# A change to a kernel

A Trainium2 kernel in raw Bass. Each change is traced through the code before it is run; then its result is given, and at the end why.

## The inputs

From the reference program:

~~~python
kernel_name = 'mk_conv_preact_d4_conv_nchw32_r4_824ed0'
~~~

The reference program's inputs, by name, type and shape:

~~~text
x: float32 [16, 32, 64, 64]
L0_conv_weights_r: float32 [4, 32, 32, 8, 16]
L0_conv_weights_i: float32 [4, 32, 32, 8, 16]
L1_conv_gain: float32 [1, 6]
L2_conv_weight: float32 [32, 32, 5, 5]
L3_conv_weights: float32 [32, 32, 64, 64]
~~~

## The kernel

This version passes the check below. Parts that the changes do not touch are left out, as marked.

~~~python
from contextlib import ExitStack
import numpy as np
import concourse.bass as bass
from concourse import mybir
F32 = mybir.dt.float32
F16 = mybir.dt.float16
I32 = mybir.dt.int32
ALU = mybir.AluOpType
ACT = mybir.ActivationFunctionType
AX = mybir.AxisListType
B, C, N = 16, 32, 64
P = 128
Q = B * C // P
IB = P // C
PIX = N * N
CH = 512
NCH = PIX // CH
ROWS = CH // N
SLOT = N // 2
KT = 16
# ... lines 21 to 25 left out
KX = sum(len(b) for b in L0_BLOCKS)
SLOT_AT = [[8 * (f // 2) + 2 * k + f % 2 for k in range(4)] for f in range(SLOT // 4)]
PS = 8
# ... lines 29 to 34 left out
START = 32
# ... lines 36 to 45 left out
    fw = np.stack([np.cos(ang * np.outer(n, kt)), -np.sin(ang * np.outer(n, kt))], 1)
# ... lines 47 to 55 left out
    fw = np.stack([np.cos(ang * np.outer(n, s)), -np.sin(ang * np.outer(n, s))], 1)
# ... lines 57 to 64 left out
    f0 = np.zeros((N, 2, N, 2))
# ... lines 66 to 80 left out
    th = 2 * np.pi / PS * (np.outer(y, y) + np.outer(x, x))
# ... lines 82 to 109 left out
        high = out[k].astype(np.float16)
# ... lines 111 to 118 left out
    th = 2 * np.pi / N * np.outer(a, b)
# ... lines 120 to 122 left out
class Program:
    def __init__(self, nc, ctx, ins, out):
        self.nc, self.ins, self.out, self.names = nc, ins, out, set()
        self.ctx = ctx
        self.X = self.sb(ctx, "X", [P, Q, PIX])
        self.ident = self.sb(ctx, "ident", [P, P])
# ... lines 129 to 135 left out
        self.rstd = self.sb(ctx, "rstd", [P, Q])
        self.shift = self.sb(ctx, "shift", [P, Q])
        self.eps = self.sb(ctx, "eps", [P, 2])
        self.banks = ctx.enter_context(nc.psum_tensor("bank", [P, 8, CH], F32))
        self.psum = [self.banks[:, i] for i in range(8)]
# ... lines 141 to 145 left out
    def sb(self, ctx, name, shape, dt=F32):
        return ctx.enter_context(self.nc.sbuf_tensor(name, shape, dt))
    def sem(self, name):
        assert name not in self.names
        self.names.add(name)
        return self.ctx.enter_context(self.nc.semaphore(name))
    def keep_warm(self, pe, n):
        for _ in range(n):
# ... lines 154 to 158 left out
        at = (NCH + 2) * q
# ... lines 160 to 168 left out
        summed, read, deviation, done = (self.sem(f"{name}_{x}") for x in ("sum", "var", "dev", "norm"))
# ... lines 170 to 173 left out
            def _(sp):
                for t, n in loads:
                    sp.dma_start(t[:], self.ins[n]).then_inc(const, 16)
                for to, of in copies:
                    sp.dma_start(to, of).then_inc(const, 16)
                if loads or copies:
                    sp.wait_ge(const, 16 * (len(loads) + len(copies)))
            @block.tensor
            def _(pe):
                pe.matmul(sm[:, 0:2 * Q], self.pair[:], self.st[:].rearrange("p q t -> p (q t)"),
                          start=True, stop=True).then_inc(summed, 1)
            @block.scalar
            def _(act):
                act.wait_ge(read, 4)
                act.activation(self.sd[:], self.var[:], ACT.Sqrt, bias=self.eps[:, 0:1]).then_inc(deviation, 1)
# ... lines 189 to 202 left out
    def normalise(self, act, dst, q, c, ready, patches=False):
        to, of = dst[:, c * CH:(c + 1) * CH], self.X[:, q, c * CH:(c + 1) * CH]
        if patches:
            to = to.rearrange("p (a y x) -> p a y x", a=PS, x=PS)
            of = of.rearrange("p (y a x) -> p a y x", y=PS, x=PS)
        act.activation(to, of, ACT.Identity,
                       scale=self.rstd[:, bass.ds(q, 1)], bias=self.shift[:, bass.ds(q, 1)]).then_inc(ready, 1)
def kernel_spectra_stage(pr, loads, filt):
    nc, ps = pr.nc, pr.psum
# ... lines 212 to 215 left out
    turned, rows_read = pr.sem("ks_turned"), pr.sem("ks_rows_read")
    made, made_read = pr.sem("ks_made"), pr.sem("ks_made_read")
    stored, step, eps = pr.kf_stored, pr.sem("ks_step"), pr.sem("ks_eps")
    x_groups = pr.ins["x"].rearrange("(q b) c h w -> q (b c) (h w)", b=IB)
    with ExitStack() as ctx:
        spec = [pr.sb(ctx, f"ks_spec{p}", [P, QUADS, 2, IB, N]) for p in range(2)]
        src = [pr.sb(ctx, f"ks_src{p}", [P, C // 2, 2, P]) for p in range(2)]
        rows = [pr.sb(ctx, f"ks_rows{p}", [P, 2, 2 * SLOT, C]) for p in range(2)]
        fw = pr.sb(ctx, "ks_fw", [P, N])
        fh, fh0 = (pr.sb(ctx, f"ks_{n}", [P, 2, P]) for n in ("fh", "fh0"))
        with nc.Block() as block:
            @block.sync
            def _(sp):
# ... lines 229 to 238 left out
                with sp.Fori(0, Q - 1) as i:
                    sp.dma_start(pr.X[:, i, :], x_groups[i]).then_inc(x_loaded, 16)
                    for p in range(2):
                        sp.wait_ge(turned, START + 8 * i + 4 * p + 4)
                        load(2 * i + p + 2, p)
                sp.dma_start(pr.X[:, Q - 1, :], x_groups[Q - 1]).then_inc(x_loaded, 16)
# ... lines 245 to 249 left out
            def _(pe):
                def transform_rows(n, p, m, nth):
                    for g in range(2):
                        if m == 0:
                            pe.wait_ge(loaded[p][g], 16 * nth + 16)
                        pe.wait_ge(rows_read, START + 8 * n + 4 * m + 2 * g - 2)
# ... lines 256 to 260 left out
                        last.then_inc(turned, 1)
                def transform_columns(n, p, u):
                    if u == 0:
                        pe.wait_ge(rows_read, START + 8 * n + 8)
                    pe.wait_ge(made_read, START + 4 * n + u - 1)
                    banks = [ps[4 + 2 * (u % 2) + j] for j in range(2)]
                    def product(f, m, j, part, slots, mats):
                        half, at = slice(j * N, (j + 1) * N), SLOT * part + 4 * f
                        to = (f % 2 * 2 + m) * P
                        return pe.matmul(banks[j][0:slots * C, to:to + P],
                                         rows[p][half, m, at:at + slots].rearrange("p s c -> p (s c)"), mats[half, part],
                                         start=part == 0, stop=part == 1)
# ... lines 273 to 278 left out
                    last.then_inc(made, 1)
# ... lines 280 to 286 left out
                pe.sem_inc(turned, START)
                pe.sem_inc(made, START)
# ... lines 289 to 299 left out
            def _(dve):
# ... lines 301 to 303 left out
                dve.sem_inc(rows_read, START)
                with dve.Fori(0, tiles // 2) as i:
                    for p in range(2):
                        n = 2 * i + p
                        for m in range(2):
# ... lines 309 to 313 left out
                            if m == 0:
                                dve.wait_ge(made, START + 4 * n - 4)
                            for g in range(2):
                                dve.wait_ge(turned, START + 4 * n + 2 * m + g + 1)
                                for r in range(2):
                                    dve.tensor_copy(rows[p][:, m, :, C // 2 * g + r:C // 2 * (g + 1):2],
                                                    ps[2 * g + r][:].rearrange("p (c n) -> p n c", n=N)
                                                    ).then_inc(rows_read, 1)
# ... lines 322 to 324 left out
            def _(act):
                act.sem_inc(made_read, START)
                for p in range(2):
                    act.sem_inc(stored[p], START)
                with act.Fori(0, tiles // 2) as i:
                    for p in range(2):
                        n = 2 * i + p
                        act.wait_ge(stored[p], START + 32 * i)
                        for u in range(4):
                            act.wait_ge(made, START + 4 * n + u + 1)
                            for j in range(2):
                                c = act.copy(spec[p][:, 2 * u:2 * u + 2, :, j:IB:2].rearrange("p f t m k -> p f m t k"),
                                             ps[4 + 2 * (u % 2) + j][:].rearrange("p (f m t k) -> p f m t k", f=2, m=2, t=2))
                            c.then_inc(made_read, 1)
                        act.wait_ge(made_read, START + 4 * n + 4)
                        for part in range(2):
# ... lines 341 to 511 stand in the diff
        with nc.Block() as block:
            @block.sync
            def _(sp):
                for p in range(2):
                    sp.wait_ge(pr.kf_stored[p], START + 16 * (C // IB))
                for w in range(4):
                    for part, n in enumerate(("L0_conv_weights_r", "L0_conv_weights_i")):
                        to = (w % 2 * 2 + part) * C
                        sp.dma_start(wb[to:to + C, w // 2].rearrange("p o x y -> p (o x y)"),
                                     pr.ins[n][w].rearrange("i o x y -> i (o x y)")).then_inc(w_loaded, 16)
                for q in range(Q - 1):
                    sp.wait_ge(negated, S * q + S)
                    for part in range(2):
                        for k in range(4):
                            sp.dma_start(pr.xf[q, part, :, S * k:S * k + S].rearrange("c k n -> c (k n)"),
                                         xm[q % 2][k * C:(k + 1) * C, part].rearrange("p s k r b -> p (s k r b)")
                                         ).then_inc(moved[q % 2], 16)
                    sp.wait_ge(moved[q % 2], 128 * (q // 2) + 128)
                    for w in range(4):
                        for part in range(2):
                            to = (w % 2 * 2 + part) * C
                            n = len(L0_BLOCKS[w])
                            sp.dma_start(xb[to:to + C, w // 2, q, :, 0:n].rearrange("c k x r b -> c k (x r b)"),
# ... lines 535 to 537 left out
            def _(pe):
                filt.spread_largest(pe)
                fwd.products(pe)
            def last_group(eng, copy, blocks):
                eng.wait_ge(negated, S * Q)
                for w in blocks:
                    n = len(L0_BLOCKS[w])
                    for part in range(2):
                        to = (w % 2 * 2 + part) * C
                        for k in range(4):
                            copy(xb[to:to + C, w // 2, Q - 1, S * k:S * k + S, 0:n].rearrange(
                                "c s x r b -> c s (x r b)"),
                                xm[(Q - 1) % 2][k * C:(k + 1) * C, part, :, L0_OFF[w]:L0_OFF[w] + n].rearrange(
# ... lines 551 to 566 stand in the diff
                filt.find_power(dve)
                fwd.low_parts(dve)
# ... lines 569 to 580 stand in the diff
    used = [len(b) for b in L0_BLOCKS]
    PAIR = 4 * K2
    seq = pr.sem("m0_seq")
    with ExitStack() as ctx:
        scaled = pr.sb(ctx, "c2_scaled", [P, C, KS * KS])
        parts = [pr.sb(ctx, f"c2_part{i}", [P, C, KS * KS], F16) for i in range(2)]
        with nc.Block() as block:
            @block.tensor
            def _(pe):
                pe.wait_ge(w_loaded, 16 * 8)
                pe.wait_ge(xb_loaded, 16 * 8 * (Q - 1))
                for t in range(KT // 4):
                    for n in range(PAIR):
                        for w in range(4):
# ... lines 595 to 598 left out
                            at = slice(w % 2 * 2 * C, (w % 2 + 1) * 2 * C)
# ... lines 600 to 604 left out
            def copy_out(copy, t, bank):
                for kt in (2 * bank, 2 * bank + 1):
                    for w in range(4):
                        copy(y[kt % 4 * C:(kt % 4 + 1) * C, t, L0_OFF[w]:L0_OFF[w] + used[w]].rearrange(
                            "p x r b -> p (x r b)"),
                            ps[bank][w * C:(w + 1) * C, kt % 2 * CH // 2:kt % 2 * CH // 2 + used[w] * 2 * B])
            @block.vector
            def _(dve):
                filt.lay_out(dve, scaled, parts, seq)
                for p in range(2):
                    dve.wait_ge(pr.kf_stored[p], START + 16 * (C // IB))
                for t in range(KT // 4):
                    dve.wait_ge(mixed, t + 1)
                    copy_out(dve.tensor_copy, t, 2 * t)
            @block.scalar
            def _(act):
                for p in range(2):
                    act.wait_ge(pr.kf_stored[p], START + 16 * (C // IB))
                for t in range(KT // 4):
                    act.wait_ge(mixed, t + 1)
                    copy_out(act.copy, t, 2 * t + 1)
            @block.gpsimd
            def _(pool):
                for p in range(2):
                    pool.wait_ge(pr.kf_stored[p], START + 16 * (C // IB))
                pool.memset(y[:, :, KX:].rearrange("p s x r b -> p s (x r b)"), 0.0)
def inverse_stage(pr, name, y, slots, modes, mats, rows4, loads, copies):
    nc, ps = pr.nc, pr.psum
# ... lines 633 to 635 left out
    AHEAD = 3
    per = CH // (rows4 * N)
    staged, turned, turned_read = (pr.sem(f"{name}_{n}") for n in ("staged", "turned", "turned_read"))
    made, made_read, turned2, turned2_read = (pr.sem(f"{name}_{n}") for n in
                                              ("made", "made_read", "turned2", "turned2_read"))
    pixels, added, step, next_const = (pr.sem(f"{name}_{n}") for n in ("pixels", "added", "step", "next_const"))
    padded = pr.sem(f"{name}_padded")
    with ExitStack() as ctx:
        yq = pr.sb(ctx, f"{name}_yq", [P, SG, modes, 2, IB])
        cols = pr.sb(ctx, f"{name}_cols", [P, slots, IB, C])
        rows = pr.sb(ctx, f"{name}_rows", [P, N, slots, 2])
        tt = [pr.sb(ctx, f"{name}_tt{p}", [P, CH]) for p in range(4)]
        mh, mh0, mw = mats
        with nc.Block() as block:
            @block.sync
            def _(sp):
                for t, n in loads:
                    sp.dma_start(t[:], pr.ins[n]).then_inc(next_const, 16)
                for to, of in copies:
                    sp.dma_start(to, of).then_inc(next_const, 16)
                sp.wait_ge(next_const, 16 * (len(loads) + len(copies)))
# ... lines 657 to 661 left out
            def _(pool):
                if K < P:
                    pool.memset(cols[K:P], 0.0).then_inc(padded, 1)
                else:
                    pool.sem_inc(padded, 1)
                with pool.Fori(1, Q) as q:
                    pool.wait_ge(turned, START + SG * q)
                    for s in range(SG):
                        stage(pool, q, s)
            @block.tensor
            def _(pe):
                pe.sem_inc(turned, START)
                with pe.Fori(0, Q) as q:
                    def turn(s):
                        pe.wait_ge(staged, SG * q + s + 1)
                        if s >= 4:
                            pe.wait_ge(turned_read, SG * q + s - 3)
                        pe.sem_inc(pr.pace, 1)
                        for b in range(IB):
                            m = pe.transpose(ps[s % 4][0:K, b * P:(b + 1) * P],
                                             yq[:, s].rearrange("p k r b -> p (k r) b")[:, :, b], pr.ident[:])
                        m.then_inc(turned, 1)
# ... lines 684 to 686 left out
                    for s in range(SG):
                        if s + AHEAD < SG:
                            turn(s + AHEAD)
                        pe.wait_ge(turned_read, SG * q + s + 1)
# ... lines 691 to 762 left out
    nc, ps = pr.nc, pr.psum
    SG = SLOT // 4
    turned, first, first_read, made, pixels, added, stored = (pr.sem(f"i3_{n}") for n in (
        "turned", "first", "first_read", "made", "pixels", "added", "stored"))
    turned_read, made_read = ([pr.sem(f"i3_{n}{e}") for e in range(2)] for n in ("turned_read", "made_read"))
# ... lines 768 to 780 left out
            def _(sp):
                for c in range(NCH):
                    for q in range(Q):
                        sp.wait_ge(added, Q * c + q + 1)
                        at = slice(c * CH, (c + 1) * CH)
                        sp.dma_start(out_groups[q][:, at], pr.X[:, q, at]).then_inc(stored, 16)
                sp.wait_ge(stored, 16 * NCH * Q)
            @block.tensor
            def _(pe):
                def turn(b):
                    for a in range(SG * b, SG * b + SG):
                        q, half = a % SG // 2, a % 2
                        if a >= 4:
                            wait_read(pe, turned_read, turned_by, a - 3)
                        for s in range(4):
                            m = pe.transpose(ps[a % 4][:, s * P:(s + 1) * P],
                                             xm[:, 4 * half + s, :, :, IB * q + b].rearrange("p k r -> p (k r)"),
                                             pr.ident[:])
                        m.then_inc(turned, 1)
# ... lines 800 to 866 left out
            def _(act):
                for a in range(SLOT):
                    copy_turned(act, act.copy, 1, a)
                for k in range(SLOT):
                    copy_made(act, act.copy, 1, k)
def l1_edge_stage(pr, means, tables, edge, mm):
    nc, ps = pr.nc, pr.psum
# ... lines 874 to 876 left out
    gained, mask, mats = (pr.sem(f"e1_{n}") for n in ("gained", "mask", "mats"))
# ... lines 878 to 894 left out
            def _(sp):
                sp.dma_start(gain[:], pr.ins["L1_conv_gain"].rearrange("a n -> n a")).then_inc(gained, 16)
            @block.scalar
            def _(act):
                act.wait_ge(seq, 10)
                act.activation(g1[:], g2[:], ACT.Sqrt, bias=sq_eps[:, 0:1]).then_inc(root, 1)
# ... lines 901 to 994 left out
    nc, ps = pr.nc, pr.psum
    ready, turned = pr.sem("p1_ready"), pr.sem("p1_turned")
    turned_read, filtered, added, scaled = (pr.sem(f"p1_{n}") for n in ("turned_read", "filtered", "added", "scaled"))
    finished, step = pr.sem("p1_finished"), pr.sem("p1_step")
    with ExitStack() as ctx:
        src = pr.sb(ctx, "p1_src", [P, PIX])
# ... lines 1001 to 1008 left out
                    def turn(j):
                        pe.wait_ge(ready, NCH * q + j + 1)
                        if j >= 2:
                            pe.wait_ge(turned_read, NCH * q + j - 1)
                        for k in range(4):
                            m = pe.transpose(ps[j % 2][:, k * P:(k + 1) * P],
                                             src[:, (4 * j + k) * P:(4 * j + k + 1) * P], pr.ident[:])
                        m.then_inc(turned, 1)
# ... lines 1017 to 1067 left out
            def _(pool):
                with pool.Fori(0, Q) as q:
                    for j in range(NCH):
                        pool.wait_ge(scaled, NCH * q + j + 1)
                        pool.wait_ge(added, START + NCH * q + j + 1)
                        x = pr.X[:, q, j * CH:(j + 1) * CH].rearrange("p (y a x) -> p a y x", y=PS, x=PS)
                        pool.tensor_tensor(x, x, tmp[j % 2][:].rearrange("p a (y x) -> p a y x", x=PS),
                                           ALU.add).then_inc(finished, 1)
class Filter5:
    def __init__(self, pr, ctx):
        self.pr = pr
        self.raw = pr.sb(ctx, "c2_raw", [P, C, KS * KS])
        self.high, self.low = (pr.sb(ctx, f"c2_{n}", [P, 3, 3, 4, C], F16) for n in ("w_high", "w_low"))
# ... lines 1081 to 1102 left out
    def spread_largest(self, pe):
        bank = self.pr.psum[7]
# ... lines 1105 to 1108 left out
    def find_power(self, dve):
        bank, power = self.pr.psum[7], self.power
# ... lines 1111 to 1134 left out
        for to, of in zip((self.high, self.low), parts):
# ... lines 1136 to 1140 left out
def l2_stage(pr, filt):
    nc, ps = pr.nc, pr.psum
    ready, padded, high, low = ([pr.sem(f"c2_{n}{b}") for b in range(IB)] for n in ("ready", "padded", "high", "low"))
# ... lines 1144 to 1147 left out
    with ExitStack() as ctx:
# ... lines 1149 to 1151 left out
        with nc.Block() as block:
# ... lines 1153 to 1159 left out
            def pad(eng, copy, q, b):
# ... lines 1161 to 1167 left out
                eng.wait_ge(padded[b], PADS * q + 6)
                first, second = R[0:2 * C, b], R[2 * C:P, b]
                even, odd = (first, second) if b % 2 == 0 else (second, first)
                copy(even[:, 0:HP:HP - 1, :], even[:, 1:HP - 2:HP - 4, :]).then_inc(padded[b], 1)
                copy(odd[:, HP - 2, :], odd[:, HP - 3, :]).then_inc(padded[b], 1)
                copy(odd[:, HP - 1, :], odd[:, 1, :]).then_inc(padded[b], 1)
            def low_part(eng, q, b):
                eng.wait_ge(high[b], q + 1)
                eng.tensor_tensor(rl[:, q, b].rearrange("p k w -> p (k w)"), R[:, b].rearrange("p k w -> p (k w)"),
                                  rh[:, q, b].rearrange("p k w -> p (k w)"), ALU.subtract).then_inc(low[b], 1)
            @block.scalar
            def _(act):
                act.wait_ge(scales, 1)
                def group(q, pads):
                    def normalise(b):
                        at = slice(b * C, (b + 1) * C)
                        act.wait_ge(low[b], START + q)
                        for p in range(4 if pads else 2):
                            to, of = parity(q, b, p)
                            act.activation(to, of, ACT.Identity, scale=nrm[at, 0, bass.ds(q, 1)],
                                           bias=nrm[at, 1, bass.ds(q, 1)]).then_inc(ready[b], 1)
# ... lines 1189 to 1191 left out
                    for b in range(IB):
# ... lines 1193 to 1199 left out
                        act.copy(rh[:, q, b].rearrange("p k w -> p (k w)"), R[:, b].rearrange("p k w -> p (k w)")
                                 ).then_inc(high[b], 1)
# ... lines 1202 to 1205 left out
            def _(pool):
                for b in range(IB):
                    pool.sem_inc(low[b], START)
                with pool.Fori(1, Q) as q:
                    for b in range(IB):
                        low_part(pool, q, b)
            @block.tensor
            def _(pe):
                pr.keep_warm(pe, 26)
                for q in range(Q):
                    for n in range(TILES // 2):
# ... lines 1217 to 1219 left out
                        def product(odd, oy, ky, kx, t, rows, start, stop):
                            b = 2 * pair + odd
                            w = ((filt.high, filt.high, filt.low), (filt.high_odd, filt.high_odd, filt.low_odd))[odd][t]
                            d = (rh, rl, rh)[t]
                            y, x = HALF * half + 2 - ky, 2 - kx
                            return pe.matmul(ps[2 * n + (oy + odd) % 2][2 * oy * C:2 * (oy + 1) * C, :],
                                             w[rows, ky, kx, 2 * oy:2 * oy + 2].rearrange("p o c -> p (o c)"),
                                             d[rows, q, b, y:y + HALF, x:x + HN], start=start, stop=stop)
# ... lines 1228 to 1234 left out
                        for i, (kx, t) in enumerate(terms):
                            for odd in range(2):
                                for oy in range(2):
                                    first = 2 * C * ((oy + odd) % 2)
                                    m = product(odd, oy, 2 * oy, kx, t, slice(first, first + 2 * C), False,
# ... lines 1240 to 1242 left out
            def _(dve):
                dve.sem_inc(added, START)
                dve.tensor_scalar(nrm[:, 0, :], pr.rstd[:], X_UP, None, ALU.mult)
                dve.tensor_scalar(nrm[:, 1, :], pr.shift[:], X_UP, None, ALU.mult).then_inc(scales, 1)
                dve.wait_ge(scales, 1)
                for b in range(IB):
                    at = slice(b * C, (b + 1) * C)
                    for p in range(2, 4):
                        to, of = parity(0, b, p)
                        dve.tensor_scalar(to, of, nrm[at, 0, 0:1], nrm[at, 1, 0:1], ALU.mult, ALU.add
                                          ).then_inc(ready[b], 1)
                    pad(dve, dve.tensor_copy, 0, b)
                    low_part(dve, 0, b)
                with dve.Fori(0, Q) as q:
                    for n in range(TILES // 2):
# ... lines 1258 to 1264 left out
                        for odd, oy, ox in np.ndindex(2, 2, 2):
                            b = 2 * (n % 2) + odd
                            at = slice(b * C, (b + 1) * C)
                            o = 2 * oy + ox
                            x = pr.X[at, q, :].rearrange("p (y r x s) -> p y r x s", r=2, x=HN, s=2)[
                                :, HALF * half:HALF * half + HALF, oy, :, ox]
                            of = ps[2 * n + (oy + odd) % 2][o * C:(o + 1) * C, :]
                            dve.scalar_tensor_tensor(x, of.rearrange("p (y x) -> p y x", x=HN),
                                                     filt.power[at, 2:3], x, ALU.mult, ALU.add).then_inc(added, 1)
                    dve.wait_ge(added, START + 32 * q + 32)
                    for c in range(NCH // 2, NCH):
                        pr.chunk_stats(dve, q, c, step)
# ... lines 1277 to 1283 stand in the diff
                load_kernel_spectra(sp, pr, kf0, 0, 0, loaded0)
            @block.tensor
            def _(pe):
                fwd.products(pe)
            @block.vector
            def _(dve):
# ... lines 1290 to 1298 stand in the diff
            at = (2 * s2 + part) * C
            sp.dma_start(to[at:at + C].rearrange("c j o k -> c j (o k)"),
                         pr.kf[2 * i + s2, pair * 2 * C:(pair + 1) * 2 * C, part].rearrange(
                             "(j c) t n -> c j (t n)", j=2)).then_inc(loaded, 16)
def l3_mix_stage(pr, xm, kf0, loaded):
    nc, ps = pr.nc, pr.psum
    PAIRS = SLOT // 8
    UNITS = 4
    H = N // 2
    staged, copied, mixed, mixed_read, fix, zeroed = (pr.sem(f"m3_{n}") for n in (
        "staged", "copied", "mixed", "mixed_read", "fix", "zeroed"))
    with ExitStack() as ctx:
        kf = [kf0, pr.sb(ctx, "m3_kf1", [P, 2, C, N])]
        xp = [pr.sb(ctx, f"m3_xp{p}", [P, 2, H, 2, 2 * B]) for p in range(2)]
        def spectrum(i, l, j, s2):
            at = (2 * (l // 2) + j) * C
            return xm[at:at + C, 2 * i + s2, H * (l % 2):H * (l % 2) + H]
# ... lines 1316 to 1319 left out
        def clear(eng, half):
            eng.memset(xp[half][0:2 * C, :, :, 1], 0.0)
            return eng.memset(xp[half][2 * C:P, :, :, 0], 0.0)
        with nc.Block() as block:
            @block.sync
            def _(sp):
                load_kernel_spectra(sp, pr, kf[1], 0, 1, loaded[1])
                with sp.Fori(1, PAIRS) as i:
                    for p in range(2):
                        sp.wait_ge(mixed, START + UNITS * i + 2 * p - 2)
                        load_kernel_spectra(sp, pr, kf[p], i, p, loaded[p])
            @block.gpsimd
            def _(pool):
                clear(pool, 0).then_inc(zeroed, 1)
            @block.vector
            def _(dve):
                def stage(i, l):
                    for j in range(2):
                        dve.tensor_copy(real(l, j, 0), spectrum(i, l, j, 0).rearrange("p k r b -> p k (r b)"))
                        for s2 in range(2):
                            of, to = spectrum(i, l, j, s2), imaginary(l, j, s2)
# ... lines 1341 to 1361 left out
            def _(pe):
                pe.sem_inc(mixed, START)
                pr.keep_warm(pe, 16)
                pe.wait_ge(zeroed, 2)
                with pe.Fori(0, PAIRS) as i:
                    for l in range(UNITS):
# ... lines 1368 to 1373 left out
                        pe.sem_inc(pr.pace, 1)
# ... lines 1375 to 1383 left out
            def _(act):
                act.sem_inc(mixed_read, START)
# ... lines 1386 to 1413 left out
def matrices(pr, ctx, shapes, dt=F32):
    tiles = [pr.sb(ctx, f"c_{n}", shape, dt) for n, shape in shapes]
    return tiles, [(t, n) for t, (n, _) in zip(tiles, shapes)]
def four_layers(nc, ins, out, stop=None):
    with ExitStack() as ctx:
        pr = Program(nc, ctx, ins, out)
# ... lines 1420 to 1422 left out
        with ExitStack() as first:
            filt = Filter5(pr, first)
            with ExitStack() as layer:
                fwd, fwd_loads = matrices(pr, layer, [("l0_fw", [P, 2, 4 * KT]), ("l0_fh", [P, 2, 2 * KX])], F16)
# ... lines 1427 to 1453 left out
        with ExitStack() as layer:
            xm = pr.sb(layer, "xm", [P, SLOT // 4, N, 2, B])
# ... lines 1456 to 1466 left out
        def _(sp):
            og = pr.out.rearrange("(q b) c h w -> q (b c) (h w)", b=IB)
            for q in range(Q):
                sp.dma_start(og[q], pr.X[:, q, :]).then_inc(s, 16)
            sp.wait_ge(s, 64)
_INS = ["x", "L0_conv_weights_r", "L0_conv_weights_i", "L1_conv_gain", "L2_conv_weight", "L3_conv_weights"]
def kernel(**inputs):
# ... lines 1474 to 1478 left out
    ins = {n: nc.dram_tensor(f"in_{n}", a.shape, F16 if a.dtype == np.float16 else F32, kind="ExternalInput").ap()
# ... lines 1480 to 1484 left out
~~~

## The check

Each version is built for the chip and then run in the instruction-level simulator with its race detector on. The run must end, and the outputs must be finite and agree with the reference within bounds. A version can fail by a data race, a semaphore race, a deadlock, NaN or inf, wrong values, a read of memory that it has not written, or a refusal by the build. The simulator fills memory that was never written with NaN and refuses most reads of bytes that still belong to an earlier tile.

## Change 1, to the kernel above

~~~diff
--- before.py
+++ after.py
@@ -341,171 +341,171 @@
                             act.dma_start(pr.kf[:, :, part, n, :].rearrange("s p n -> p s n"),
                                           spec[p][:, :, part].rearrange("p s o k -> p s (o k)")).then_inc(stored[p], 16)
 class Forward:
-    def __init__(self, pr, ctx, name, mats, slot_at, rows_by_act, norm_by_act, norm_by_dve):
+    AHEAD = 3
+    RING = 4
+    def __init__(self, pr, ctx, name, mats, slot_at, rows_by_act, normal_by):
         self.pr, self.slot_at = pr, slot_at
-        self.norm_by_act, self.norm_by_dve = norm_by_act, norm_by_dve
-        self.by = [1 if j % 2 and rows_by_act else 0 for j in range(NCH)]
+        self.S = len(slot_at)
+        self.RW = 2 * 2 * 4 * self.S
         self.fw, self.fh, self.fh0 = mats
+        per = NCH // self.S
+        place = {(0, q, j): 2 * (NCH * q + j) for q in range(Q) for j in range(NCH)}
+        place |= {(1, q, s): 2 * (NCH * q + NCH + per * s + 2) + 1 for q in range(Q) for s in range(self.S)}
+        self.units = sorted(place, key=place.get)
+        self.at = {u: n for n, u in enumerate(self.units)}
+        self.rows_by = ["act" if j in rows_by_act else "dve" for j in range(NCH)]
+        self.normal_by = normal_by
         self.turned, self.turned_read, self.high, self.made, self.kept = (
             pr.sem(f"{name}_{n}") for n in ("turned", "turned_read", "high", "made", "kept"))
-        self.ready = [pr.sem(f"{name}_ready{c}") for c in range(NCH)]
-        self.rows_read = [pr.sem(f"{name}_rows_read{e}") for e in range(2)]
-        self.S = len(slot_at)
-        self.G = NCH + self.S
-        self.RW = 2 * 2 * 4 * self.S
-        self.src = pr.sb(ctx, f"{name}_src", [P, PIX])
-        self.th, self.tl = ([pr.sb(ctx, f"{name}_{n}{p}", [P, CH], F16) for p in range(4)] for n in ("th", "tl"))
-        self.rows = pr.sb(ctx, f"{name}_rows", [P, N, 2, 4 * self.S])
-        self.ch, self.cl = (pr.sb(ctx, f"{name}_{n}", [P, IB, 4 * self.S, C], F16) for n in ("ch", "cl"))
-    def wait_rows(self, pe, q, j):
-        for e in range(2):
-            n = self.by[:j + 1].count(e)
-            if n:
-                pe.wait_ge(self.rows_read[e], self.by.count(e) * q + n)
+        self.ready = {e: pr.sem(f"{name}_ready_{e}") for e in ("act", "dve", "pool")}
+        self.rows_read = {e: pr.sem(f"{name}_rows_read_{e}") for e in ("act", "dve")}
+        self.src = pr.sb(ctx, f"{name}_src", [P, self.RING, CH])
+        self.th, self.tl = (pr.sb(ctx, f"{name}_{n}", [P, self.RING, CH], F16) for n in ("th", "tl"))
+        self.rows = [pr.sb(ctx, f"{name}_rows{p}", [P, N, 2, 4 * self.S]) for p in range(2)]
+    def normal_count(self, e, q, j):
+        return sum(self.normal_by(*divmod(m, NCH)) == e for m in range(NCH * q + j + 1))
+    def rows_count(self, e, q, j):
+        return self.rows_by.count(e) * q + self.rows_by[:j + 1].count(e)
+    def wait_evicted(self, eng, n):
+        kind, q, i = self.units[n]
+        if kind:
+            eng.wait_ge(self.kept, self.S * q + i + 1)
+        else:
+            e = self.rows_by[i]
+            eng.wait_ge(self.rows_read[e], self.rows_count(e, q, i))
+    def wait_source_free(self, eng, q, j):
+        m = NCH * q + j - self.RING
+        if m >= 0:
+            eng.wait_ge(self.turned, self.at[0, m // NCH, m % NCH] + 1)
+    def rows_before(self, n):
+        kind, q, i = self.units[n]
+        return self.at[0, q, NCH - 1] + 1 if kind and i == 0 else 0
     def products(self, pe):
-        ps, S, G, RW = self.pr.psum, self.S, self.G, self.RW
-        AHEAD = 3
+        ps, width = self.pr.psum, self.fh.shape[-1]
         def product(to, h, l, m):
             pe.matmul(to, h, m[:, 0], start=True, stop=False)
             pe.matmul(to, h, m[:, 1], start=False, stop=False)
             return pe.matmul(to, l, m[:, 0], start=False, stop=True)
-        pe.sem_inc(self.turned, START)
+        def turn(n):
+            kind, q, i = self.units[n]
+            if n >= self.RING:
+                pe.wait_ge(self.turned_read, n - self.RING + 1)
+            if kind == 0:
+                e = self.normal_by(q, i)
+                pe.wait_ge(self.ready[e], self.normal_count(e, q, i))
+                for k in range(4):
+                    m = pe.transpose(ps[n % 4][:, k * P:(k + 1) * P],
+                                     self.src[:, (NCH * q + i) % self.RING, k * P:(k + 1) * P], self.pr.ident[:])
+            else:
+                if i == 0:
+                    for e in ("act", "dve"):
+                        if e in self.rows_by:
+                            pe.wait_ge(self.rows_read[e], self.rows_count(e, q, NCH - 1))
+                for k in range(4):
+                    m = pe.transpose(ps[n % 4][:, k * P:(k + 1) * P],
+                                     self.rows[q % 2][:, :, :, self.slot_at[i][k]].rearrange("p h r -> p (h r)"),
+                                     self.pr.ident[:])
+            m.then_inc(self.turned, 1)
+        def multiply(n):
+            kind, q, i = self.units[n]
+            pe.wait_ge(self.turned_read, n + 1)
+            if n >= 4:
+                self.wait_evicted(pe, n - 4)
+            bank, th, tl = ps[4 + n % 4], self.th[:, n % self.RING], self.tl[:, n % self.RING]
+            for k in range(4):
+                at = slice(k * P, (k + 1) * P)
+                w = width if kind else self.RW
+                m = product(bank[:, k * w:(k + 1) * w], th[:, at], tl[:, at], self.fh if kind else self.fw)
+            if kind and i == 0 and self.fh0 is not None:
+                for b in range(IB):
+                    at = slice(b * P, b * P + C)
+                    m = product(bank[0:C, b * width:(b + 1) * width], th[:, at], tl[:, at], self.fh0)
+            m.then_inc(self.made, 1)
         self.pr.keep_warm(pe, 7)
-        with pe.Fori(0, Q) as q:
-            def turn(j):
-                pe.wait_ge(self.ready[j], q + 1)
-                if j >= 4:
-                    pe.wait_ge(self.turned_read, G * q + j - 3)
-                for k in range(4):
-                    at = (4 * j + k) * P
-                    m = pe.transpose(ps[j % 4][:, k * P:(k + 1) * P], self.src[:, at:at + P], self.pr.ident[:])
-                m.then_inc(self.turned, 1)
-            for j in range(AHEAD):
-                turn(j)
-            for j in range(NCH):
-                if j + AHEAD < NCH:
-                    turn(j + AHEAD)
-                pe.wait_ge(self.turned_read, G * q + j + 1)
-                if j < 4:
-                    pe.wait_ge(self.kept, START + S * q + j - 3)
-                else:
-                    self.wait_rows(pe, q, j - 4)
-                for k in range(4):
-                    at = slice(k * P, (k + 1) * P)
-                    m = product(ps[4 + j % 4][:, k * RW:(k + 1) * RW], self.th[j % 4][:, at], self.tl[j % 4][:, at],
-                                self.fw)
-                m.then_inc(self.made, 1)
-            self.wait_rows(pe, q, NCH - 1)
-            def turn_columns(s):
-                if s >= 4:
-                    pe.wait_ge(self.turned_read, G * q + NCH + s - 3)
-                for k in range(4):
-                    m = pe.transpose(ps[s % 4][:, k * P:(k + 1) * P],
-                                     self.rows[:, :, :, self.slot_at[s][k]].rearrange("p h r -> p (h r)"),
-                                     self.pr.ident[:])
-                m.then_inc(self.turned, 1)
-            for s in range(AHEAD):
-                turn_columns(s)
-            for s in range(S):
-                if s + AHEAD < S:
-                    turn_columns(s + AHEAD)
-                pe.wait_ge(self.turned_read, G * q + NCH + s + 1)
-                if s >= 4:
-                    pe.wait_ge(self.kept, START + S * q + s - 3)
-                width = self.fh.shape[-1]
-                for b in range(IB):
-                    at = slice(4 * s, 4 * s + 4)
-                    m = product(ps[4 + s % 4][:, b * width:(b + 1) * width],
-                                self.ch[:, b, at].rearrange("p s c -> p (s c)"),
-                                self.cl[:, b, at].rearrange("p s c -> p (s c)"), self.fh)
-                if s == 0 and self.fh0 is not None:
-                    for b in range(IB):
-                        m = product(ps[4][0:C, b * width:(b + 1) * width], self.ch[:, b, 0], self.cl[:, b, 0],
-                                    self.fh0)
-                m.then_inc(self.made, 1)
-    def copy_rows(self, eng, copy, q, j):
-        eng.wait_ge(self.made, self.G * q + j + 1)
-        copy(self.rows[:, ROWS * j:ROWS * j + ROWS].rearrange("p h r k -> p (h r k)"),
-             self.pr.psum[4 + j % 4][:, 0:4 * self.RW]).then_inc(self.rows_read[self.by[j]], 1)
-    def high_parts(self, act, keep, looped=True):
-        pr, ps, S, G = self.pr, self.pr.psum, self.S, self.G
-        act.sem_inc(self.kept, START)
-        def group(q, more):
-            def normalise_next(f):
-                if more and f in self.norm_by_act:
-                    c = self.norm_by_act[f]
-                    pr.normalise(act, self.src, q + 1, c, self.ready[c])
-            for j in range(NCH):
-                act.wait_ge(self.turned, START + G * q + j + 1)
-                if j >= 4:
-                    act.wait_ge(self.made, G * q + j - 3)
-                act.copy(self.th[j % 4][:], ps[j % 4][:]).then_inc(self.high, 1)
-                normalise_next(j)
-                if j > 1 and self.by[j - 2]:
-                    self.copy_rows(act, act.copy, q, j - 2)
-            for j in range(NCH - 2, NCH):
-                if self.by[j]:
-                    self.copy_rows(act, act.copy, q, j)
-            def keep_filling(s):
-                act.wait_ge(self.made, G * q + NCH + s + 1)
-                keep(q, s).then_inc(self.kept, 1)
-            for s in range(S):
-                act.wait_ge(self.turned, START + G * q + NCH + s + 1)
-                act.copy(self.ch[:, :, 4 * s:4 * s + 4].rearrange("p b s c -> p s b c"),
-                         ps[s % 4][:].rearrange("p (s b c) -> p s b c", s=4, b=IB)).then_inc(self.high, 1)
-                normalise_next(NCH + s)
-                if s >= 3:
-                    keep_filling(s - 3)
-            for s in range(S - 3, S):
-                keep_filling(s)
-        for c in range(4, NCH):
-            pr.normalise(act, self.src, 0, c, self.ready[c])
-        if looped:
-            with act.Fori(0, Q - 1) as q:
-                group(q, True)
+        turned = 0
+        for n in range(len(self.units)):
+            while turned < min(n + self.AHEAD + 1, len(self.units)) and self.rows_before(turned) <= n:
+                turn(turned)
+                turned += 1
+            multiply(n)
+    def copy_rows(self, eng, e, copy, n):
+        kind, q, j = self.units[n]
+        if kind or self.rows_by[j] != e:
+            return
+        eng.wait_ge(self.made, n + 1)
+        if q >= 2:
+            eng.wait_ge(self.turned, self.at[1, q - 2, self.S - 1] + 1)
+        copy(self.rows[q % 2][:, ROWS * j:ROWS * j + ROWS].rearrange("p h r k -> p (h r k)"),
+             self.pr.psum[4 + n % 4][:, 0:4 * self.RW]).then_inc(self.rows_read[e], 1)
+    def normalise(self, eng, e, q, j):
+        pr = self.pr
+        if q >= Q or self.normal_by(q, j) != e:
+            return
+        self.wait_source_free(eng, q, j)
+        to, of = self.src[:, (NCH * q + j) % self.RING], pr.X[:, q, j * CH:(j + 1) * CH]
+        scale, shift = pr.rstd[:, q:q + 1], pr.shift[:, q:q + 1]
+        if e == "act":
+            m = eng.activation(to, of, ACT.Identity, scale=scale, bias=shift)
         else:
-            for q in range(Q - 1):
-                group(q, True)
-        group(Q - 1, False)
+            m = eng.tensor_scalar(to, of, scale, shift, ALU.mult, ALU.add)
+        m.then_inc(self.ready[e], 1)
+    def high_parts(self, act, keep):
+        ps, units = self.pr.psum, self.units
+        def evict(n):
+            kind, q, i = units[n]
+            self.copy_rows(act, "act", act.copy, n)
+            if kind:
+                act.wait_ge(self.made, n + 1)
+                keep(q, i, ps[4 + n % 4]).then_inc(self.kept, 1)
+        for j in range(NCH):
+            if j < self.RING:
+                self.normalise(act, "act", 0, j)
+        evicted = 0
+        for n, (kind, q, i) in enumerate(units):
+            for m in range(evicted, max(evicted, self.rows_before(n), n - self.AHEAD)):
+                evict(m)
+            evicted = max(evicted, self.rows_before(n), n - self.AHEAD)
+            act.wait_ge(self.turned, n + 1)
+            if n >= self.RING:
+                act.wait_ge(self.made, n - self.RING + 1)
+            if kind == 0:
+                act.copy(self.th[:, n % self.RING], ps[n % 4][:]).then_inc(self.high, 1)
+                self.normalise(act, "act", *divmod(NCH * q + i + self.RING, NCH))
+            else:
+                act.copy(self.th[:, n % self.RING].rearrange("p (b s c) -> p s b c", b=IB, s=4),
+                         ps[n % 4][:].rearrange("p (s b c) -> p s b c", s=4, b=IB)).then_inc(self.high, 1)
+        for n in range(evicted, len(units)):
+            evict(n)
     def low_parts(self, dve):
-        pr, ps, S, G = self.pr, self.pr.psum, self.S, self.G
-        def normalise(q, c):
-            at = slice(c * CH, (c + 1) * CH)
-            dve.tensor_scalar(self.src[:, at], pr.X[:, q, at], pr.rstd[:, bass.ds(q, 1)], pr.shift[:, bass.ds(q, 1)],
-                              ALU.mult, ALU.add).then_inc(self.ready[c], 1)
-        def group(q, more):
-            def normalise_next(f):
-                if more and f in self.norm_by_dve:
-                    normalise(q + 1, self.norm_by_dve[f])
-            for j in range(NCH):
-                dve.wait_ge(self.high, G * q + j + 1)
-                dve.tensor_tensor(self.tl[j % 4][:], ps[j % 4][:], self.th[j % 4][:], ALU.subtract
+        ps, units = self.pr.psum, self.units
+        for j in range(self.RING):
+            self.normalise(dve, "dve", 0, j)
+        evicted = 0
+        for n, (kind, q, i) in enumerate(units):
+            for m in range(evicted, max(evicted, self.rows_before(n), n - self.AHEAD)):
+                self.copy_rows(dve, "dve", dve.tensor_copy, m)
+            evicted = max(evicted, self.rows_before(n), n - self.AHEAD)
+            dve.wait_ge(self.high, n + 1)
+            if kind == 0:
+                dve.tensor_tensor(self.tl[:, n % self.RING], ps[n % 4][:], self.th[:, n % self.RING], ALU.subtract
                                   ).then_inc(self.turned_read, 1)
-                normalise_next(j)
-                if j and not self.by[j - 1]:
-                    self.copy_rows(dve, dve.tensor_copy, q, j - 1)
-            if not self.by[NCH - 1]:
-                self.copy_rows(dve, dve.tensor_copy, q, NCH - 1)
-            for s in range(S):
-                dve.wait_ge(self.high, G * q + NCH + s + 1)
-                at = slice(4 * s, 4 * s + 4)
-                dve.tensor_tensor(self.cl[:, :, at].rearrange("p b s c -> p s b c"),
-                                  ps[s % 4][:].rearrange("p (s b c) -> p s b c", s=4, b=IB),
-                                  self.ch[:, :, at].rearrange("p b s c -> p s b c"), ALU.subtract
+                self.normalise(dve, "dve", *divmod(NCH * q + i + self.RING, NCH))
+            else:
+                sorted_by = "p (b s c) -> p s b c"
+                dve.tensor_tensor(self.tl[:, n % self.RING].rearrange(sorted_by, b=IB, s=4),
+                                  ps[n % 4][:].rearrange("p (s b c) -> p s b c", s=4, b=IB),
+                                  self.th[:, n % self.RING].rearrange(sorted_by, b=IB, s=4), ALU.subtract
                                   ).then_inc(self.turned_read, 1)
-                normalise_next(NCH + s)
-        for c in range(4):
-            normalise(0, c)
-        with dve.Fori(0, Q - 1) as q:
-            group(q, True)
-        group(Q - 1, False)
+        for n in range(evicted, len(units)):
+            self.copy_rows(dve, "dve", dve.tensor_copy, n)
 def l0_forward_stage(pr, filt, mats, xb, wb, w_loaded, xb_loaded, y):
     nc, ps = pr.nc, pr.psum
     negated, moved = pr.sem("f0_negated"), [pr.sem(f"f0_moved{g}") for g in range(2)]
     S = KT // 4
     with ExitStack() as ctx:
-        fwd = Forward(pr, ctx, "f0", mats, [[S * k + s for k in range(4)] for s in range(S)],
-                      False, {1: 0, 3: 1, 5: 2, 7: 3, 9: 4, 11: 5}, {8: 6, 10: 7})
+        def normal_by(q, j):
+            return "dve" if j in ((0, 1) if q == 0 else (2,)) else "act" if j in ((2,) if q == 0 else (6,)) else "pool"
+        fwd = Forward(pr, ctx, "f0", mats, [[S * k + s for k in range(4)] for s in range(S)], (1, 5), normal_by)
         size = 2 * S * KX * 2 * IB
         xm = [y.rearrange("p t x r b -> p (t x r b)")[:, g * size:(g + 1) * size].rearrange(
             "p (t s x r b) -> p t s x r b", t=2, s=S, x=KX, r=2) for g in range(2)]
@@ -551,16 +551,16 @@
                                     "c s x r b -> c s (x r b)"))
             @block.scalar
             def _(act):
-                def keep(q, s):
+                def keep(q, s, bank):
                     if s == 0 and q >= 2:
                         act.wait_ge(moved[q % 2], 128 * (q // 2))
                     if s == 0 and q == 0:
                         for p in range(2):
                             act.wait_ge(pr.kf_stored[p], START + 16 * (C // IB))
-                    made = ps[4 + s % 4][:, 0:IB * 2 * KX].rearrange("p (b k r) -> p k r b", b=IB, r=2)
+                    made = bank[:, 0:IB * 2 * KX].rearrange("p (b k r) -> p k r b", b=IB, r=2)
                     act.copy(xm[q % 2][:, 0, s], made)
                     return act.copy(xm[q % 2][:, 1, s, :, 1, :], made[:, :, 0, :])
-                fwd.high_parts(act, keep, False)
+                fwd.high_parts(act, keep)
                 last_group(act, act.copy, (0, 1))
             @block.vector
             def _(dve):
@@ -569,12 +569,16 @@
                 last_group(dve, dve.tensor_copy, (2, 3))
             @block.gpsimd
             def _(pool):
-                for q in range(Q):
-                    for s in range(S):
-                        pool.wait_ge(fwd.kept, START + S * q + s + 1)
-                        pool.tensor_tensor(xm[q % 2][:, 1, s, :, 0, :],
+                for j in range(fwd.RING):
+                    fwd.normalise(pool, "pool", 0, j)
+                for kind, q, i in fwd.units:
+                    if kind == 0:
+                        fwd.normalise(pool, "pool", *divmod(NCH * q + i + fwd.RING, NCH))
+                    else:
+                        pool.wait_ge(fwd.kept, S * q + i + 1)
+                        pool.tensor_tensor(xm[q % 2][:, 1, i, :, 0, :],
                                            pr.zero[:].unsqueeze(2).broadcast_to([P, KX, IB]),
-                                           xm[q % 2][:, 0, s, :, 1, :], ALU.subtract).then_inc(negated, 1)
+                                           xm[q % 2][:, 0, i, :, 1, :], ALU.subtract).then_inc(negated, 1)
 def l0_mix_stage(pr, filt, xb, wb, w_loaded, xb_loaded, y):
     nc, ps = pr.nc, pr.psum
     mixed = pr.sem("m0_mixed")
@@ -1277,7 +1281,9 @@
                     pr.group_stats(dve, q, step)
 def l3_forward_stage(pr, mats, xm, kf0, loaded0):
     with ExitStack() as ctx:
-        fwd = Forward(pr, ctx, "f3", mats, SLOT_AT, True, {2: 0, 4: 1, 6: 2, 8: 3}, {9: 4, 10: 5, 12: 6, 14: 7})
+        def normal_by(q, j):
+            return "dve" if q == 0 and j < 2 else "act" if q == 0 and j == 2 else "pool"
+        fwd = Forward(pr, ctx, "f3", mats, SLOT_AT, (3, 7), normal_by)
         with pr.nc.Block() as block:
             @block.sync
             def _(sp):
@@ -1290,9 +1296,12 @@
                 fwd.low_parts(dve)
             @block.scalar
             def _(act):
-                fwd.high_parts(act, lambda q, s: act.copy(
-                    xm[:, s, :, :, bass.ds(IB * q, IB)].rearrange("p k r b -> p b r k"),
-                    pr.psum[4 + s % 4][:].rearrange("p (b r k) -> p b r k", b=IB, r=2)))
+                fwd.high_parts(act, lambda q, s, bank: act.copy(
+                    xm[:, s, :, :, IB * q:IB * q + IB], bank[:].rearrange("p (b r k) -> p k r b", b=IB, r=2)))
+            @block.gpsimd
+            def _(pool):
+                for m in range(NCH * Q):
+                    fwd.normalise(pool, "pool", *divmod(m, NCH))
 def load_kernel_spectra(sp, pr, to, i, pair, loaded):
     for s2 in range(2):
         for part in range(2):
~~~

### Trace

**Step 1. Hunks in order.**
- `Forward.__init__`: a merged list `units` of row units (0,q,j) and column units (1,q,s). `src` becomes a ring [P,4,512], `th`/`tl` rings of 4 for both kinds, `rows` two buffers; `ch`/`cl` go. `ready` and `rows_read` are now one semaphore per engine.
- `products`: unrolled. Unit n turns into bank n%4 and multiplies into bank 4+n%4. The START offsets on `turned` and `kept` go.
- `copy_rows`, `normalise`, `high_parts`, `low_parts`: lagged evictions and refill of the source four chunks ahead.
- `l0_forward_stage`: `normal_by`, the `keep` signature, and a pool loop that normalises and negates.
- `l3_forward_stage`: `normal_by`, the `keep` lambda, a new gpsimd body.

**Step 2. Unit order.** Q=4, NCH=8. For f0, S=4 and per=2, so column (q,s) follows row m=8q+10+2s. For f3, S=8 and per=1, so it follows m=8q+10+s. The last column of q is at 8q+16 (f0) or 8q+17 (f3), and the next group starts at 8q+18. Keys are distinct and columns ascend in (q,s), so `kept >= S*q+i+1` names the right column. Each engine's `rows_read` increments also follow row order, matching `rows_count`.

**Step 3. Space and widths.** f0 before: src 16 + th/tl 8 + rows 8 + ch/cl 8 = 40 KiB; now 8+8+16 = 32. f3: 56 before, 48 now. Could early writes land on `ks_spec` while its DMAs are in flight? Forward is entered at the same place in the stage, and the old src, th/tl and rows were already written early over the same 32 KiB. No new byte is reached. Row products use width RW=64 (f0) or 128 (f3), so 4*RW is 256 or 512 floats, within a bank. Column widths are 2*KX and 128, as before.

**Step 4. Turn banks and th/tl.** turn(n) waits `turned_read >= n-3`, so DVE has read bank n%4 for unit n-4. DVE waited `high`, so ACT's read of that bank was over too: no two engines share the bank. ACT writes `th[n%4]` after `made >= n-3`, that is after multiply(n-4), which itself followed DVE's read of the old th. DVE writes `tl[n%4]` after `high >= n+1`, which carries that same wait. For n=4: turned_read 1, made 1. For n=0..3 the slots are fresh.

**Step 5. Product banks.** multiply(n) calls `wait_evicted(pe, n - 4)`. The evictor handles n-4 at the start of iteration n, because the range stops before n-3, and it does so before waiting for turned or high of n. It needs `made >= n-3`, already issued. multiply(n) needs `turned_read >= n+1`, which comes after that iteration. There is no cycle in the steady case.

Bank 7 in f0 also serves `spread_largest`/`find_power`. The first new write there is multiply(3), after turned_read 4, which DVE gives only after `find_power` in its program. The elided body of `find_power` is not judged.

**Step 6. Column start: can turn(X) of (1,q,0) block?** It waits for row 7 of q from both engines.
- q=0, either stage: order row7,row8,row9,row10,X, so row 7 is X-4 and rows_before = X-3. PE meets turn(X) before multiply(X-3). The evictor reaches iteration X needing only turned X, high X and made X-4 from earlier iterations; it then evicts X-4 with made X-3. multiply(X-4) precedes turn(X). Closed.
- f0 middle q: column (q-1,3) lies between, row 7 is X-5, evicted at iteration X-1.
- f0 q=3: order row31, (2,3), X. rows_before = X-1, so turn(X) comes just before multiply(X-1). At iteration X the range extends to X-1 and evicts X-2, needing made X-1 from multiply(X-2), already issued. turn(X-1) was issued at n=X-4, so iteration X-1 completes.
- f3 q=3: row31,(2,5),(2,6),(2,7),X gives row 7 = X-4, the first case again. Here ACT evicts row 7; its iteration X-1 does not need turn(X).

**Step 7. Double-buffered rows.** Row (q+2,0) writes rows[q%2] before the last columns of q in list order. Does anything stop it? `eng.wait_ge(self.turned, self.at[1, q - 2, self.S - 1] + 1)` does. In f3, row (2,0) is unit n and column (0,7) is n+3, so the wait is turned >= n+4. PE issues turn(n+3) before multiply(n), while the copy is due at iteration n+4. It is both safe and reachable. In f0 the column is n+1.

**Step 8. Source ring.** Chunk m waits for the turn of m-4. `normalise` runs for m=0..3 first, then m+4 at every row unit, and `q >= Q` ends it; f3's pool runs all m. Counts by engine at f0: q=0 has dve 0,1, act 2, pool 3..7; row (1,2) waits ready_dve 3, row (1,6) waits ready_act 2. Each semaphore has one incrementer, in m order. A different engine overwriting a slot is ordered through PE's ready wait and `turned`. rstd, shift and X come from earlier blocks.

**Step 9. Pool in f0: does waiting on `kept` starve PE?** At column n pool has already normalised four rows past every preceding row. The units n+1..n+3 hold at most three rows. ACT evicts n after at most turned n+4 and made n+1, both possible with those rows. For (2,0), `keep` waits moved[0] >= 128; sync issues these after negated 4, long since given. For (3,0), moved[1] 128 follows negated 8. No cycle appears. Pool's negation still follows `kept`, and xm reuse still follows `moved`.

**Step 10. Layout and legality.** Turned columns arrive as (s b c) and are stored as (b s c), so `th[:, k*P:(k+1)*P]` is batch k with (s c), the old ch[:, b, 4s:4s+4]. fh0 takes `b*P:b*P+C`, slot 0, the old ch[:, b, 0]. Its start=True clears bits only after the column groups have closed, so it just overwrites partitions 0..31. The f3 keep changes loop order only, (b r k) to k r b on both sides. Pool's `tensor_scalar` uses SBUF fp32 with [P,1] scalars and touches no PSUM; the Trainium skill does not forbid it.

**Step 11. Leftovers.** Removed START waits: all remaining users of `turned` and `kept` in the printed code count from zero, and each waits for at least 1. Names such as `f0_ready_pool` are unique. Uses of `fwd` in left-out lines cannot be checked.

**Step 12. Weighing.** No fault was found. The riskiest access is the copy of row (q+2,0) into rows[q%2] while columns of q remain unturned; the `turned` wait in `copy_rows` closes it. The remaining risk is a builder rule on pool's new `tensor_scalar`, or an elided line. The forecast is a pass.

Verdict before the run: it passes the check (chance of passing: 85 in 100).

### Result

The version passed the check. It also gave the right result on a Trainium2 chip.

## Why change 1 passed

A near version deadlocked:

~~~text
DeadlockException: Deadlock detected!
simulate(): machine quiescent with 21 timeline(s) still parked — deadlock:
  core 0 I-1143: parked on SemWait { wait: SyncWait { sync_type: semaphore, id: 127, ant_name: Some("f0_negated"), wait_mode: sem_ge_imm, wait_value: Some(12), wait_reg: None }, receive_overhead_ns: 0 }
  core 0 I-2000: parked on SemWait { wait: SyncWait { sync_type: semaphore, id: 139, ant_name: Some("f0_rows_read_dve"), wait_mode: sem_ge_imm, wait_value: Some(24), wait_reg: None }, receive_overhead_ns: 29 }
[cut]
~~~

From that version to this one (the hunks that bear on the fault; 2 others are left out):

~~~diff
--- before.py
+++ after.py
@@ -378,4 +378,7 @@
         if m >= 0:
             eng.wait_ge(self.turned, self.at[0, m // NCH, m % NCH] + 1)
+    def rows_before(self, n):
+        kind, q, i = self.units[n]
+        return self.at[0, q, NCH - 1] + 1 if kind and i == 0 else 0
     def products(self, pe):
         ps, width = self.pr.psum, self.fh.shape[-1]
@@ -420,9 +423,9 @@
             m.then_inc(self.made, 1)
         self.pr.keep_warm(pe, 7)
-        for n in range(self.AHEAD):
-            turn(n)
+        turned = 0
         for n in range(len(self.units)):
-            if n + self.AHEAD < len(self.units):
-                turn(n + self.AHEAD)
+            while turned < min(n + self.AHEAD + 1, len(self.units)) and self.rows_before(turned) <= n:
+                turn(turned)
+                turned += 1
             multiply(n)
     def copy_rows(self, eng, e, copy, n):
@@ -476,5 +481,9 @@
         for j in range(self.RING):
             self.normalise(dve, "dve", 0, j)
+        evicted = 0
         for n, (kind, q, i) in enumerate(units):
+            for m in range(evicted, max(evicted, self.rows_before(n), n - self.AHEAD)):
+                self.copy_rows(dve, "dve", dve.tensor_copy, m)
+            evicted = max(evicted, self.rows_before(n), n - self.AHEAD)
             dve.wait_ge(self.high, n + 1)
             if kind == 0:
@@ -488,7 +497,5 @@
                                   self.th[:, n % self.RING].rearrange(sorted_by, b=IB, s=4), ALU.subtract
                                   ).then_inc(self.turned_read, 1)
-            if n >= self.AHEAD:
-                self.copy_rows(dve, "dve", dve.tensor_copy, n - self.AHEAD)
-        for n in range(len(units) - self.AHEAD, len(units)):
+        for n in range(evicted, len(units)):
             self.copy_rows(dve, "dve", dve.tensor_copy, n)
 def l0_forward_stage(pr, filt, mats, xb, wb, w_loaded, xb_loaded, y):
~~~

The tightest place is the first column unit of q=3 in the f0 stage, X. With `per` = 2 the order is row 30, column (2,2), row 31, column (2,3), X, so row 31 is X-2. `turn(X)` waits for every row of q=3, and `rows_count` gives 6·3+6 = 24 for DVE.

The near version called `turn(n + self.AHEAD)`, hence `turn(X)` before `multiply(X-3)`. PE then waited for a copy of row 31, whose product stood later in its own stream. The message shows this: a wait for `f0_rows_read_dve` at 24. Likely the other parked wait, `f0_negated` at 12, is sync waiting for column (2,3), also not yet multiplied.

Two parts prevent it. `self.rows_before(turned) <= n` holds `turn(X)` until just before `multiply(X-1)`. DVE's range up to `self.rows_before(n)` copies row 31 at the start of iteration X, before it waits for `high`. The old lag copied X-2 only at the end of iteration X+1, which itself needs X turned, so delaying PE alone would still hang (not run). The rule comes from the code: a wait must not need work placed later in its own engine's stream.

The trace in hindsight. The forecast was right. Step 6 decided it: its f0 q=3 case has row 31 at X-2, `rows_before` = X-1, and the copy at iteration X, which is exactly the near version's failure point. Step 12 ranked the `rows[q%2]` reuse as riskiest, yet the near run shows the tighter place was this row-to-column turn. Step 5 rested partly on the left-out body of `find_power`, step 3 on the unseen entry place, and step 11 on unseen uses of `fwd`. The pass settles these for the check, and the right result on the chip supports them there, as well as the Pool `tensor_scalar` that step 12 left open.

To carry over. When two kinds of work are merged into one unit order with a fixed look-ahead and eviction lag, compute at the last group too how many units separate a consumer from its last producer. Check that distance against both the issuing engine's look-ahead and the evictor's lag.
